# A change to a kernel

A Trainium2 kernel in Tile for eight cores. Each change is traced through the code before it is run; then its result is given, and at the end why.

## The inputs

From the reference program:

~~~python
kernel_name = 'mk_decoder_postln_d1_seqx_r4_0be323'
~~~

The reference program's inputs, by name, type and shape, before any split over the cores:

~~~text
x: bfloat16 [16, 256, 256]
ctx_1024: bfloat16 [16, 256, 256]
L0_attn_A: bfloat16 [256]
L0_attn_B: bfloat16 [256, 256]
L0_attn_W: bfloat16 [256, 256]
L0_attn_b: bfloat16 [256]
L0_xattn_Wq: bfloat16 [256, 256]
L0_xattn_bq: bfloat16 [256]
L0_xattn_Wk: bfloat16 [256, 256]
L0_xattn_bk: bfloat16 [256]
L0_xattn_Wv: bfloat16 [256, 256]
L0_xattn_bv: bfloat16 [256]
L0_xattn_Wo: bfloat16 [256, 256]
L0_xattn_bo: bfloat16 [256]
L0_ffn_router_w1: bfloat16 [256, 128]
L0_ffn_router_w2: bfloat16 [128, 16]
L0_ffn_w1: bfloat16 [16, 256, 512]
L0_ffn_w2: bfloat16 [16, 256, 512]
L0_ffn_w3: bfloat16 [16, 512, 256]
~~~

## The kernel

This version passes the check below.

~~~python
import numpy as np
import ml_dtypes
from contextlib import ExitStack
from types import SimpleNamespace
import concourse.bass as bass
from concourse import mybir
F32 = mybir.dt.float32
BF16 = mybir.dt.bfloat16
I32 = mybir.dt.int32
ACT = mybir.ActivationFunctionType
ALU = mybir.AluOpType
PSUM = bass.MemoryType.PSUM
WIN = 50
QW = 178
NPM = 5
def input_shard_spec():
    ax = ("core_a", "core_b", "hbm")
    return {"x": (ax, None, None), "ctx_1024": (ax, None, None)}
def _consts():
    pos = np.arange(256, dtype=np.float64)
    inv = 1.0 / 10000.0 ** (np.arange(0, 16, 2) / 16.0)
    fr = pos[None, :] * np.concatenate([inv, inv])[:, None]
    sgn = np.where(np.arange(16) < 8, -1.0, 1.0)[:, None]
    cos, sin = np.cos(fr), np.sin(fr) * sgn
    tabq = np.tile(np.concatenate([cos, sin], 0) / 4.0, (4, 1))
    tabkc = np.tile(cos, (8, 1))
    tabks = np.tile(sin, (8, 1))
    k = np.arange(128)[:, None]
    q = np.arange(256)[None, :]
    m0 = (np.abs(q - k) <= WIN).astype(np.float64)
    m1 = (np.abs(q - k - 128) <= WIN).astype(np.float64)
    ex = np.zeros((128, 2, 128))
    for hf in range(2):
        for j in range(4):
            for i in range(32):
                ex[(hf * 4 + j) * 16 + i % 16, hf, j * 32 + i] = 1
    iota = np.tile(np.arange(256)[None, :], (128, 1))
    parts = [np.eye(128), tabq, tabkc, tabks, m0, m1, ex.reshape(128, 256), iota]
    return np.concatenate(parts, 1).astype(ml_dtypes.bfloat16)
def _body(kx, safe):
    with ExitStack() as st:
        tc, nc, ins, out = kx.tc, kx.tc.nc, kx.ins, kx.out
        cb, cf, ti = kx.cb, kx.cf, kx.ti
        PE, DVE, SC, GP = nc.tensor, nc.vector, nc.scalar, nc.gpsimd
        cp = st.enter_context(tc.tile_pool(name="cp", bufs=1))
        wp = st.enter_context(tc.tile_pool(name="wp", bufs=1))
        rp = st.enter_context(tc.tile_pool(name="rp", bufs=2))
        psB = st.enter_context(tc.tile_pool(name="psB", bufs=2, space=PSUM))
        psC = st.enter_context(tc.tile_pool(name="psC", bufs=1, space=PSUM))
        est = ExitStack()
        ps = SimpleNamespace(E=est.enter_context(tc.tile_pool(name="psE", bufs=4, space=PSUM, reuse_waits="tile")))
        def pA2():
            return ps.A.tile([128, 1024], F32, tag="A", name="psA2")
        def pA(dt=F32):
            if ps.E is None:
                v = pA2()[:, 0:512]
            else:
                v = ps.E.tile([128, 512], F32, tag="E", name="psE1")[:]
            return v if dt == F32 else v.bitcast(BF16)
        def pB(dt=F32):
            t = psB.tile([128, 512], F32, tag="B", name="psB1")
            return t[:] if dt == F32 else t[:].bitcast(BF16)
        cd = psC.tile([128, 1024], F32, name="cd")
        def pD(dt=F32):
            v = cd[:, 512:1024]
            return v if dt == F32 else v.bitcast(BF16)
        cbt = cp.tile([128, 1920], BF16, name="cbt")
        def shared(tag, nm, kb=4):
            return cp.tile([128, kb * 512], BF16, tag=tag, name=nm)
        s5 = shared("S5", "xcn")
        xn = s5[:, 0:1024].rearrange("p (a b) -> p a b", a=4)
        cn = s5[:, 1024:2048].rearrange("p (a b) -> p a b", a=4)
        wn = {}
        s1 = shared("S1", "wn1")
        s3 = shared("S3", "wn2")
        s2 = shared("S2", "wtr")
        s4 = shared("S4", "xcT")
        s6 = shared("S6", "vaug")
        s7 = shared("S7", "kqcat", 9)
        def part(t, i, a=2):
            return t[:, i * 512:(i + 1) * 512].rearrange("p (a b) -> p a b", a=a)
        for i, n in enumerate(("L0_attn_B", "L0_attn_W", "L0_xattn_Wq", "L0_xattn_Wk")):
            wn[n] = part(s1, i)
        for i, n in enumerate(("L0_xattn_Wv", "L0_xattn_Wo")):
            wn[n] = part(s3, i)
        rows = cp.tile([1, 6, 256], BF16, name="rows")
        cft = cp.tile([128, 130], F32, name="cft")
        tit = cp.tile([64, 128], I32, name="tit")
        rw1 = cp.tile([128, 2, 128], BF16, name="rw1")
        rw2 = cp.tile([128, 16], BF16, name="rw2")
        def wload(eng, n):
            eng.dma_start(out=wn[n], in_=ins[n][:, :].rearrange("(j p) f -> p j f", p=128))
        def xload(b):
            nc.sync.dma_start(out=xn[:, 2 * b:2 * b + 2, :], in_=ins["x"][b].rearrange("(h p) d -> p h d", p=128))
        xload(0)
        nc.scalar.dma_start(out=cbt[:, 0:128], in_=cb[:, 0:128])
        wload(nc.sync, "L0_attn_B")
        nc.scalar.dma_start(out=cn, in_=ins["ctx_1024"][:, :, :].rearrange("b (h p) d -> p (b h) d", p=128))
        for i, n in enumerate(("L0_attn_A", "L0_xattn_bk", "L0_attn_b", "L0_xattn_bq", "L0_xattn_bv", "L0_xattn_bo")):
            nc.gpsimd.dma_start(out=rows[0:1, i, :], in_=ins[n][:].rearrange("(o d) -> o d", o=1))
        wload(nc.sync, "L0_attn_W")
        xload(1)
        wload(nc.scalar, "L0_xattn_Wk")
        wload(nc.sync, "L0_xattn_Wq")
        nc.scalar.dma_start(out=cbt[:, 128:], in_=cb[:, 128:])
        wload(nc.sync, "L0_xattn_Wv")
        nc.sync.dma_start(out=cft[:], in_=cf[:, :])
        wload(nc.sync, "L0_xattn_Wo")
        nc.sync.dma_start(out=rw1[:], in_=ins["L0_ffn_router_w1"][:, :].rearrange("(j p) f -> p j f", p=128))
        nc.sync.dma_start(out=rw2[:], in_=ins["L0_ffn_router_w2"][:, :])
        nc.sync.dma_start(out=tit[:], in_=ti[:, :])
        wg = []
        for g in range(4):
            wt = wp.tile([128, 12288], BF16, name=f"wt{g}")
            v = (wt[:, 0:4096].rearrange("p (e j f) -> p e j f", e=4, j=2),
                 wt[:, 4096:8192].rearrange("p (e j f) -> p e j f", e=4, j=2),
                 wt[:, 8192:12288].rearrange("p (e j f) -> p e j f", e=4, j=4))
            wg.append(v)
            for t, n in zip(v, ("L0_ffn_w1", "L0_ffn_w2", "L0_ffn_w3")):
                nc.sync.dma_start(out=t, in_=ins[n][g * 4:(g + 1) * 4].rearrange("e (j p) f -> p e j f", p=128))
        o = 128
        ident = cbt[:, 0:128]
        tabq = cbt[:, o:o + 256]; o += 256
        tabkc = cbt[:, o:o + 256]; o += 256
        tabks = cbt[:, o:o + 256]; o += 256
        mask = cbt[:, o:o + 512]; o += 512
        expand = cbt[:, o:o + 256]; o += 256
        iota = cbt[:, o:o + 256]
        identf = cft[:, 0:128]
        ones = cp.tile([1, 256], BF16, name="ones")
        DVE.memset(ones[:], 1.0)
        onec = cp.tile([128, 1], BF16, name="onec")
        DVE.memset(onec[:], 1.0)
        mhalf = cp.tile([128, 2], F32, name="mhalf")
        DVE.memset(mhalf[:], -0.5)
        vaug = s6[:].rearrange("p (a h i) -> p a h i", a=4, i=32)
        DVE.memset(vaug[:, :, :, 16:17], 1.0)
        rw2f = cp.tile([128, 32], F32, name="rw2f")
        DVE.memset(rw2f[:], 0.0)
        nb = cp.tile([64, 2], F32, name="nb")
        DVE.memset(nb[:], 0.0)
        pms = []
        def warm(n):
            wz = pms[0][:, 0:512]
            for _ in range(n):
                PE.matmul(cd[:, 0:512], wz[:, 0:128], wz, start=True, stop=True)
        for i in range(NPM):
            pm = cp.tile([128, 1336], BF16, name=f"pm{i}")
            pms.append(pm)
            if i == 0:
                DVE.memset(pm[:, 0:512], 0.0)
            DVE.memset(pm[:].rearrange("p (u x) -> p u x", u=2)[:, :, QW:334], 0.0)
        xT = s4[:, 0:1024].rearrange("p (a b) -> p a b", a=2)
        cT = s4[:, 1024:2048].rearrange("p (a b) -> p a b", a=2)
        def tr_act(src, dst, b, cpy, pool=None):
            p = (pool or pA)(BF16)
            for d in range(2):
                for t in range(2):
                    PE.transpose(p[:, d * 256 + t * 128:d * 256 + (t + 1) * 128], src[:, b * 2 + t, d * 128:(d + 1) * 128], ident)
            cpy(dst[:, :, b * 256:(b + 1) * 256], p[:, 0:512].rearrange("p (d t) -> p d t", d=2))
        def tr_w(n):
            p = pA(BF16)
            for k in range(2):
                for j in range(2):
                    PE.transpose(p[:, k * 256 + j * 128:k * 256 + (j + 1) * 128], wn[n][:, j, k * 128:(k + 1) * 128], ident)
            return p[:, 0:512]
        flat = lambda t: t.rearrange("p a b -> p (a b)")
        BT = part(s2, 0)
        WT = part(s2, 1)
        cols = cp.tile([128, 10], F32, name="cols")
        bperm = cp.tile([1, 16, 32], BF16, name="bperm")
        bks = cp.tile([1, 16, 16], BF16, name="bks")
        def acols():
            pcol = pD()
            PE.matmul(pcol[:, 0:1], rows[:, 0, 0:128], ones[0:1, 0:1], start=True, stop=True)
            PE.matmul(pcol[:, 1:2], rows[:, 0, 128:256], ones[0:1, 0:1], start=True, stop=True)
            DVE.tensor_copy(cols[:, 0:2], pcol[:, 0:2])
        hT = cp.tile([128, 2, 512], BF16, name="hT")
        def ssm_u(b):
            cs = slice(b * 256, (b + 1) * 256)
            pu = pB()
            for n in range(2):
                for k in range(2):
                    PE.matmul(pu[:, n * 256:(n + 1) * 256], BT[:, k, n * 128:(n + 1) * 128], xT[:, k, cs], start=(k == 0), stop=(k == 1))
            return pu
        def scan(b, pu, ns=(0, 1)):
            cs = slice(b * 256, (b + 1) * 256)
            for n in ns:
                DVE.tensor_tensor_scan(hT[:, n, cs], cols[:, n:n + 1].broadcast_to([128, 256]),
                                       pu[:, n * 256:(n + 1) * 256], 0.0, ALU.mult, ALU.add)
        def rstd_of(mv, nm):
            ve = rp.tile([128, 2], F32, name="ve" + nm, tag="ve")
            r = rp.tile([128, 2], F32, name="rstd" + nm, tag="rstd")
            GP.tensor_scalar(ve[:], mv[:, :, 1], 1e-5, None, ALU.add)
            GP.tensor_tensor(r[:], ve[:], mhalf[:], ALU.pow)
            return r
        x1t = cp.tile([128, 1024], F32, tag="S8", name="x1")
        x1 = x1t[:].rearrange("p (a b) -> p a b", a=4)
        x1T = cp.tile([128, 2, 512], BF16, name="x1T")
        def ln1_a(b):
            py = pB()
            for h in range(2):
                t = 2 * b + h
                pys = py[:, h * 256:(h + 1) * 256]
                PE.matmul(pys, ones[0:1, 0:128], rows[0:1, 2, :], start=(h == 0), stop=False, skip_group_check=True)
                PE.matmul(pys, ident, xn[:, t, :], start=False, stop=False, skip_group_check=True)
            return py
        def ln1_b(b, py):
            mv = rp.tile([128, 2, 2], F32, name="mv1", tag="mv")
            for n in range(2):
                for h in range(2):
                    t = 2 * b + h
                    PE.matmul(py[:, h * 256:(h + 1) * 256], hT[:, n, t * 128:(t + 1) * 128], WT[:, n, :], start=False, stop=(n == 1), skip_group_check=True)
            for h in range(2):
                bs = rp.tile([128, 6], F32, name="bs", tag="bs", bufs=4)
                DVE.bn_stats(bs[:], py[:, h * 256:(h + 1) * 256])
                DVE.bn_aggr(mv[:, h, :], bs[:])
            return py, mv, rstd_of(mv, "1")
        def ln1_x(b, py, mv, r):
            for h in range(2):
                DVE.tensor_scalar(x1[:, 2 * b + h, :], py[:, h * 256:(h + 1) * 256], mv[:, h, 0:1], r[:, h:h + 1], ALU.subtract, ALU.mult)
        def ln1_c(b):
            pt = pB()
            for h in range(2):
                for d in range(2):
                    PE.transpose(pt[:, d * 256 + h * 128:d * 256 + (h + 1) * 128], x1[:, 2 * b + h, d * 128:(d + 1) * 128], identf)
            SC.copy(x1T[:, :, b * 256:(b + 1) * 256], pt.rearrange("p (d t) -> p d t", d=2))
        wkA = s2[:, 1024:1536].rearrange("p (k h i) -> p k h i", k=2, i=16)
        wkB = s2[:, 1536:2048].rearrange("p (k h i) -> p k h i", k=2, i=16)
        wq = cp.tile([128, 2, 16, 32], BF16, name="wq")
        wvT = part(s3, 2)
        woT = part(s3, 3)
        kr = cp.tile([128, 2, 512], BF16, name="kr")
        kcat = s7[:, 0:2048].rearrange("p (a b) -> p a b", a=4)
        qcat = s7[:, 2048:4096].rearrange("p (a b) -> p a b", a=4)
        def prep_k():
            hv = lambda i: rows[:, i, :].rearrange("o (h i) -> o h i", i=16)
            GP.tensor_copy(bks[:, :, 0:8], hv(1)[:, :, 8:16])
            GP.tensor_copy(bks[:, :, 8:16], hv(1)[:, :, 0:8])
            GP.tensor_copy(bperm[:, :, 0:16], hv(3))
            GP.tensor_copy(bperm[:, :, 16:24], hv(3)[:, :, 8:16])
            GP.tensor_copy(bperm[:, :, 24:32], hv(3)[:, :, 0:8])
            srcs = [bperm[:].rearrange("o h i -> o (h i)")[:, g * 128:(g + 1) * 128] for g in range(4)]
            srcs += [rows[:, 1, 0:128], rows[:, 1, 128:256]]
            srcs += [bks[:].rearrange("o h i -> o (h i)")[:, g * 128:(g + 1) * 128] for g in range(2)]
            return srcs
        def kqcols(srcs):
            pc = pD()
            for i, s in enumerate(srcs):
                PE.matmul(pc[:, i:i + 1], s, ones[0:1, 0:1], start=True, stop=True)
            DVE.tensor_copy(cols[:, 2:10], pc[:, 0:8])
        def prep_wk():
            pv = tr_w("L0_xattn_Wk").rearrange("p (k h i) -> p k h i", k=2, i=16)
            SC.copy(wkA, pv)
            SC.copy(wkB[:, :, :, 0:8], pv[:, :, :, 8:16])
            SC.copy(wkB[:, :, :, 8:16], pv[:, :, :, 0:8])
        def prep_q():
            pv = tr_w("L0_xattn_Wq").rearrange("p (k h i) -> p k h i", k=2, i=16)
            SC.copy(wq[:, :, :, 0:16], pv)
            SC.copy(wq[:, :, :, 16:24], pv[:, :, :, 8:16])
            SC.copy(wq[:, :, :, 24:32], pv[:, :, :, 0:8])
        def kproj(b, m):
            cs = slice(b * 256, (b + 1) * 256)
            p = pB() if b else pA()
            for i, wk in enumerate((wkA, wkB)):
                for k in range(2):
                    PE.matmul(p[:, i * 256:(i + 1) * 256], wk[:, k].rearrange("p h i -> p (h i)")[:, m * 128:(m + 1) * 128], cT[:, k, cs], start=(k == 0), stop=(k == 1))
            return p
        def kstt(b, m, p):
            cs = slice(b * 256, (b + 1) * 256)
            t1 = rp.tile([128, 256], BF16, name="t1", tag="t1")
            t2 = rp.tile([128, 256], BF16, name="t2", tag="t2")
            DVE.scalar_tensor_tensor(t1[:], p[:, 0:256], cols[:, 6 + m:7 + m], tabkc, ALU.add, ALU.mult)
            DVE.scalar_tensor_tensor(t2[:], p[:, 256:512], cols[:, 8 + m:9 + m], tabks, ALU.add, ALU.mult)
            DVE.tensor_tensor(kr[:, m, cs], t1[:], t2[:], ALU.add)
        def kexp(b, gg):
            cs = slice(b * 256, (b + 1) * 256)
            p = pB() if b else pA()
            for i in range(2):
                PE.matmul(p[:, i * 256:(i + 1) * 256], expand[:, i * 128:(i + 1) * 128], kr[:, gg, cs], start=True, stop=True)
            SC.copy(kcat[:, gg * 2:gg * 2 + 2, cs], p.rearrange("p (g t) -> p g t", g=2))
        def vproj(b):
            p = pB() if b else pA()
            for h in range(2):
                t = 2 * b + h
                ps = p[:, h * 256:(h + 1) * 256]
                for k in range(2):
                    PE.matmul(ps, cT[:, k, t * 128:(t + 1) * 128], wvT[:, k, :], start=(k == 0), stop=False)
                PE.matmul(ps, ones[0:1, 0:128], rows[0:1, 4, :], start=False, stop=True)
            SC.copy(vaug[:, 2 * b:2 * b + 2, :, 0:16], p.rearrange("p (t h i) -> p t h i", t=2, i=16))
        def qproj(b, gg):
            cs = slice(b * 256, (b + 1) * 256)
            p = pB()
            for i in range(2):
                g = gg * 2 + i
                for k in range(2):
                    PE.matmul(p[:, i * 256:(i + 1) * 256], wq[:, k, g * 4:(g + 1) * 4, :].rearrange("p h i -> p (h i)"), x1T[:, k, cs], start=(k == 0), stop=(k == 1))
            return p
        def qstt(b, gg, p):
            cs = slice(b * 256, (b + 1) * 256)
            for i in range(2):
                g = gg * 2 + i
                DVE.scalar_tensor_tensor(qcat[:, g, cs], p[:, i * 256:(i + 1) * 256], cols[:, 2 + g:3 + g], tabq, ALU.add, ALU.mult)
        attnT = cp.tile([128, 2, 512], BF16, name="attnT")
        pmi = [0]
        mband = bass.AP(tensor=mask.tensor, offset=mask.offset, ap=[mask.ap[0], [0, 2], [334, 2], [1, QW]])
        recs = cp.tile([128, 4, 16], F32, name="recs")
        mneg = cp.tile([128, 512], BF16, name="mneg")
        GP.tensor_scalar(mneg[:], mask, -1.0, 1e9, ALU.add, ALU.mult)
        mnegb = bass.AP(tensor=mneg[:].tensor, offset=mneg[:].offset, ap=[mneg[:].ap[0], [334, 2], [1, QW]])
        if safe:
            mbias = cp.tile([128, 512], F32, name="mbias")
            DVE.tensor_scalar(mbias[:], mask, -1.0, 1e9, ALU.add, ALU.mult)
        def safe_pm(b, i):
            pm = pms[pmi[0] % NPM]
            pmi[0] += 1
            c = b * 256
            for u in range(2):
                j = (i % 2) * 2 + u
                r = slice(32 * j, 32 * j + 32)
                for qt in range(2):
                    S = pA()
                    PE.matmul(S[:, 0:256], qcat[r, i // 2, c + qt * 128:c + (qt + 1) * 128], kcat[r, i // 2, c:c + 256], start=True, stop=True)
                    sm = rp.tile([128, 256], F32, name="sm", tag="th", bufs=1)
                    mx = rp.tile([128, 1], F32, name="mx", tag="mx")
                    e = rp.tile([128, 256], BF16, name="e", tag="t1")
                    DVE.tensor_tensor(sm[:], S[:, 0:256], mbias[:, qt * 256:(qt + 1) * 256], ALU.add)
                    DVE.tensor_reduce(mx[:], sm[:], mybir.AxisListType.X, ALU.max)
                    DVE.tensor_scalar(mx[:], mx[:], -1.0, None, ALU.mult)
                    SC.activation(e[:], sm[:], ACT.Exp, bias=mx[:, 0:1])
                    pt = pA(BF16)
                    for kt in range(2):
                        PE.transpose(pt[:, kt * 128:(kt + 1) * 128], e[:, kt * 128:(kt + 1) * 128], ident)
                    DVE.tensor_copy(pm[:, u * 668:u * 668 + 512].rearrange("p (k x) -> p k x", k=2)[:, :, qt * 128:(qt + 1) * 128],
                                    pt[:, 0:256].rearrange("p (k x) -> p k x", k=2))
            return pm
        pvb = {}
        def attn(b):
            c = b * 256
            pvs = pvb[b] = [pB(), pB()] if b else [cd[:, 0:512], cd[:, 512:1024]]
            blk = lambda t, w: t.rearrange("p (k w) -> p k w", w=w)[:, :, 0:QW]
            def scores(i):
                sc = pA2()[:]
                if b:
                    for u in range(2):
                        PE.matmul(sc[:, u * 512:(u + 1) * 512].rearrange("p (k w) -> p k w", k=2)[:, :, 0:QW], ident, mnegb,
                                  start=True, stop=False, skip_group_check=True)
                for kt in range(2):
                    for u in range(2):
                        j = (i % 2) * 2 + u
                        r = slice(32 * j, 32 * j + 32)
                        PE.matmul(sc[:, u * 512 + kt * 256:u * 512 + kt * 256 + QW], kcat[r, i // 2, c + kt * 128:c + (kt + 1) * 128],
                                  qcat[r, i // 2, c + 78 * kt:c + 78 * kt + QW], start=(b == 0), stop=True, skip_group_check=True)
                return sc
            def softm(sc):
                pm = pms[pmi[0] % NPM]
                pmi[0] += 1
                v = blk(pm[:], 334)
                SC.activation(v, blk(sc, 256), ACT.Exp)
                if not b:
                    v4 = v.rearrange("p (u k) w -> p u k w", u=2)
                    DVE.tensor_tensor(v4, v4, mband, ALU.mult)
                return pm
            def pv(i, pm):
                for u in range(2):
                    h = i * 2 + u
                    for qt in range(2):
                        for kt in range(2):
                            o_ = u * 668 + kt * 256 + qt * 128
                            PE.matmul(pvs[qt][:, h * 32:h * 32 + 17], pm[:, o_:o_ + 128],
                                      vaug[:, b * 2 + kt, h, 0:17], start=(kt == 0), stop=(kt == 1))
            pl = []
            for i in range(8):
                pl.append(safe_pm(b, i) if safe else softm(scores(i)))
                if i >= 2:
                    pv(i - 2, pl[i - 2])
                if i < 7:
                    yield
            pv(6, pl[6])
            pv(7, pl[7])
            yield
        def norm(b):
            c = b * 256
            pvs = pvb[b]
            p = pD(BF16) if b else cd[:, 0:512].bitcast(BF16)
            for qt in range(2):
                rec = recs[:, b * 2 + qt, :]
                at = rp.tile([128, 256], BF16, name="at", tag="at")
                v = pvs[qt].rearrange("p (h w) -> p h w", w=32)
                DVE.reciprocal(rec, v[:, :, 16])
                DVE.tensor_tensor(at[:].rearrange("p (h w) -> p h w", w=16), v[:, :, 0:16],
                                  rec.rearrange("p (h o) -> p h o", o=1).broadcast_to([128, 16, 16]), ALU.mult)
                for d in range(2):
                    PE.transpose(p[:, d * 256 + qt * 128:d * 256 + (qt + 1) * 128], at[:, d * 128:(d + 1) * 128], ident)
            SC.copy(attnT[:, :, c:c + 256], p[:, 0:512].rearrange("p (d t) -> p d t", d=2))
        x2 = cp.tile([128, 4, 256], F32, name="x2")
        x2b = cp.tile([128, 4, 256], BF16, name="x2b")
        def post_a(b):
            x2p = rp.tile([128, 2, 256], F32, name="x2p", tag="x2p")
            mv = rp.tile([128, 2, 2], F32, name="mv2", tag="mv")
            p = pD()
            for h in range(2):
                PE.matmul(p[:, h * 256:(h + 1) * 256], ones[0:1, 0:128], rows[0:1, 5, :], start=(h == 0), stop=False, skip_group_check=True)
            for h in range(2):
                t = 2 * b + h
                for d in range(2):
                    PE.matmul(p[:, h * 256:(h + 1) * 256], attnT[:, d, t * 128:(t + 1) * 128], woT[:, d, :], start=False, stop=(d == 1), skip_group_check=True)
            bss = []
            for h in range(2):
                t = 2 * b + h
                DVE.tensor_tensor(x2p[:, h, :], p[:, h * 256:(h + 1) * 256], x1[:, t, :], ALU.add)
                bs = rp.tile([128, 6], F32, name="bs", tag="bs", bufs=4)
                bss.append(bs)
                if h:
                    DVE.bn_stats(bss[0][:], x2p[:, 0, :])
            DVE.bn_stats(bss[1][:], x2p[:, 1, :])
            for h in range(2):
                DVE.bn_aggr(mv[:, h, :], bss[h][:])
            return x2p, mv, rstd_of(mv, "2")
        def post_b(b, x2p, mv, r):
            for h in range(2):
                t = 2 * b + h
                DVE.tensor_scalar(x2[:, t, :], x2p[:, h, :], mv[:, h, 0:1], r[:, h:h + 1], ALU.subtract, ALU.mult)
                GP.tensor_copy(x2b[:, t, :], x2[:, t, :])
            pt = pD()
            for h in range(2):
                for d in range(2):
                    PE.transpose(pt[:, d * 256 + h * 128:d * 256 + (h + 1) * 128], x2[:, 2 * b + h, d * 128:(d + 1) * 128], identf)
            hi = rp.tile([128, 512], BF16, name="hi", tag="hi")
            SC.copy(hi[:], pt)
            return pt, hi
        def post_c(b, pt, hi):
            lo = rp.tile([128, 512], BF16, name="lo", tag="lo")
            DVE.tensor_tensor(lo[:], pt, hi[:], ALU.subtract)
            return hi, lo
        def router_a(b, hi, lo):
            ph = pD()
            for i, t in enumerate((hi, lo)):
                for k in range(2):
                    PE.matmul(ph[:, 0:256], rw1[:, k, :], t[:, k * 256:(k + 1) * 256], start=(i == 0 and k == 0), stop=(i == 1 and k == 1))
            th = rp.tile([128, 256], F32, name="th", tag="th", bufs=1)
            SC.activation(th[:], ph[:, 0:256], ACT.Tanh, scale=0.5)
            return ph, th
        def router_b(b, ph, th):
            sh = rp.tile([128, 256], F32, name="sh", tag="sh", bufs=1)
            DVE.scalar_tensor_tensor(sh[:], th[:], 1.0, ph[:, 0:256], ALU.add, ALU.mult)
            pl = pD()
            for hf in range(2):
                PE.matmul(pl[hf * 32:hf * 32 + 32, 0:128], rw2f[:], sh[:, hf * 128:(hf + 1) * 128], start=True, stop=True)
            return pl
        def topk(b, pl):
            lv = rp.tile([64, 192], F32, name="lv", tag="lv")
            lw = rp.tile([64, 128], F32, name="lw", tag="lw")
            tk[b] = lv
            DVE.scalar_tensor_tensor(lv[:, 0:128].bitcast(I32), pl[0:64, 0:128].bitcast(I32), -256, tit[:], ALU.bitwise_and, ALU.bitwise_or)
            cur = lv[:, 0:128]
            for r in range(8):
                v = lv[:, 128 + 8 * r:136 + 8 * r]
                DVE.max(v, cur)
                if r < 7:
                    DVE.match_replace(lw[:], v, cur, -3.0e38)
                    cur = lw[:]
                yield
        tk = {}
        def merge(b):
            lv = tk[b]
            M = rp.tile([16, 64], F32, name="M", tag="M")
            h1 = lv[32:48, 128:192]
            rev = bass.AP(tensor=h1.tensor, offset=h1.offset + 63, ap=[h1.ap[0], [-1, 64]])
            DVE.tensor_tensor(M[:], lv[0:16, 128:192], rev, ALU.max)
            ii = rp.tile([16, 64], I32, name="ii", tag="ii")
            idx = rp.tile([16, 64], BF16, name="idx", tag="idx")
            DVE.tensor_scalar(ii[:], M[:].bitcast(I32), 255, None, ALU.bitwise_and)
            DVE.tensor_copy(idx[:], ii[:])
            return M, idx
        def weights(b, M):
            lv = tk[b]
            sc = -0.5 if b else -1.0
            mx = rp.tile([16, 1], F32, name="mx", tag="mx1")
            DVE.tensor_tensor(mx[:], lv[0:16, 128:129], lv[32:48, 128:129], ALU.max)
            DVE.tensor_scalar(nb[0:16, b:b + 1], mx[:], sc, None, ALU.mult)
            DVE.tensor_scalar(nb[32:48, b:b + 1], mx[:], sc, None, ALU.mult)
            eL = rp.tile([64, 128], F32, name="eL", tag="eL", bufs=1)
            eM = rp.tile([16, 64], F32, name="eM", tag="eM", bufs=1)
            fn = ACT.Tanh if b else ACT.Exp
            SC.activation(eM[:], M[:], fn, bias=nb[0:16, b:b + 1], scale=-sc)
            SC.activation(eL[:], lv[:, 0:128], fn, bias=nb[:, b:b + 1], scale=-sc)
            if b:
                dL = rp.tile([64, 128], F32, name="dL", tag="dL", bufs=1)
                for t, n in ((eM, 16), (eL, 64)):
                    d = dL[0:n, 0:t[:].shape[1]]
                    DVE.tensor_scalar(d, t[:], -1.0, 1.0, ALU.mult, ALU.add)
                    DVE.reciprocal(d, d)
                    DVE.scalar_tensor_tensor(t[:], t[:], 1.0, d, ALU.add, ALU.mult)
            Z = rp.tile([64, 1], F32, name="Z", tag="Z")
            S = rp.tile([16, 2], F32, name="S", tag="S")
            DVE.tensor_reduce(S[:, 0:1], eM[:], mybir.AxisListType.X, ALU.add)
            DVE.tensor_reduce(Z[:], eL[:], mybir.AxisListType.X, ALU.add)
            DVE.tensor_tensor(S[:, 1:2], Z[0:16, :], Z[32:48, :], ALU.add)
            DVE.scalar_tensor_tensor(S[:, 0:1], S[:, 1:2], 1e-9, S[:, 0:1], ALU.mult, ALU.add)
            DVE.reciprocal(S[:, 0:1], S[:, 0:1])
            wv = rp.tile([16, 64], BF16, name="wv", tag="wv")
            DVE.tensor_scalar(wv[:], eM[:], S[:, 0:1], None, ALU.mult)
            return wv
        XTs, PTs = [], []
        Zl = []
        Ps = {}
        def gather_a(b, idx, eg):
            if eg == 0:
                XTs.append(shared("S1" if b == 0 else "S3", f"XT{b}")[:].rearrange("p (d e c) -> p d e c", d=2, e=16))
                Ps[b] = shared("S5", f"P{b}")[:].rearrange("p (d e c) -> p d e c", d=2, e=16)
            P = Ps[b]
            pi = pD()
            for e in range(8):
                ee = eg * 8 + e
                PE.matmul(pi[:, e * 64:(e + 1) * 64], ident[0:16, ee:ee + 1].broadcast_to([16, 128]), idx[:], start=True, stop=True)
            ib = rp.tile([128, 512], BF16, name="ib", tag="ib", bufs=2)
            SC.copy(ib[:], pi)
            for hf in range(2):
                DVE.tensor_scalar(P[:, hf, eg * 8:(eg + 1) * 8, :].rearrange("p e c -> p (e c)"), ib[:], cft[:, 128 + hf:129 + hf], None, ALU.is_equal)
        def gather_b(b, eg, cps):
            P, XT = Ps[b], XTs[b]
            if b == 0:
                pa = pA2()
            for dt in range(2):
                pg = pB() if b else pa[:, dt * 512:(dt + 1) * 512]
                for hf in range(2):
                    PE.matmul(pg, x2b[:, b * 2 + hf, dt * 128:(dt + 1) * 128],
                              P[:, hf, eg * 8:(eg + 1) * 8, :].rearrange("p e c -> p (e c)"), start=(hf == 0), stop=(hf == 1))
                cps[dt](XT[:, dt, eg * 8:(eg + 1) * 8, :].rearrange("p e c -> p (e c)"), pg)
        def pt_cols(b, idx, wv):
            pc = pD()
            for i, t in enumerate((idx, wv)):
                for par in range(2):
                    PE.matmul(pc[par * 64:(par + 1) * 64, i * 8:(i + 1) * 8], t[:], ident[0:16, par:16:2], start=True, stop=True)
            wc = rp.tile([128, 16], F32, name="wc", tag="wc")
            DVE.tensor_copy(wc[:], pc[:, 0:16])
            PTt = cp.tile([128, 1024], F32, tag="S8", name="PT1")[:].bitcast(BF16) if b else shared("S4", "PT0")[:]
            PTs.append(PTt.rearrange("p (e c) -> p e c", e=8))
            return wc
        def pt_build(b, wc, p_, eng):
            eng.tensor_scalar(PTs[b][:, p_, :], iota, wc[:, p_:p_ + 1], wc[:, 8 + p_:9 + p_], ALU.is_equal, ALU.mult)
        def ffn(b, hooks):
            XT = XTs[b]
            acc = cd[:, 0:512]
            Zt = shared("S6", f"Z{b}")[:].rearrange("p (e c) -> p e c", e=8)
            hhs = {}
            def combine(p_):
                for hf in range(2):
                    PE.matmul(acc[:, hf * 256:(hf + 1) * 256], PTs[b][:, p_, hf * 128:(hf + 1) * 128], Zt[:, p_],
                              start=(p_ == 0 and hf == 0), stop=(p_ == 7), skip_group_check=True)
            def gv(p_):
                w1, w2, w3 = wg[p_ // 2]
                pa = pA2()
                pg, pv = pa[:, 0:512], pa[:, 512:1024]
                for w, pp in ((w1, pg), (w2, pv)):
                    for i in range(2):
                        e = 2 * p_ + i
                        for ft in range(4):
                            for dt in range(2):
                                PE.matmul(pp[:, i * 256 + ft * 64:i * 256 + (ft + 1) * 64], w[:, e % 4, dt, ft * 128:(ft + 1) * 128], XT[:, dt, e, :],
                                          start=(dt == 0), stop=(dt == 1))
                sg = rp.tile([128, 512], BF16, name="sg", tag="sg", bufs=3)
                SC.activation(sg[:], pg, ACT.Silu)
                hh = hhs[p_] = rp.tile([128, 8, 64], BF16, name="hh", tag="hh", bufs=3)
                DVE.tensor_tensor(hh[:].rearrange("p a b -> p (a b)"), pv, sg[:], ALU.mult)
            def yz(p_):
                w3, hh = wg[p_ // 2][2], hhs[p_]
                py = pB()
                for ft in range(4):
                    for i in range(2):
                        e = 2 * p_ + i
                        PE.matmul(py[i * 64:(i + 1) * 64, 0:256], hh[:, i * 4 + ft, :], w3[:, e % 4, ft, :], start=(ft == 0), stop=(ft == 3))
                SC.copy(Zt[:, p_], py[:, 0:256])
            for p_ in range(8):
                gv(p_)
                if p_ >= 1:
                    yz(p_ - 1)
                if p_ >= 2:
                    combine(p_ - 2)
                for h in hooks.get(p_, ()):
                    h()
            yz(7)
            combine(6)
            combine(7)
            return acc
        def tail(b, acc):
            chk = b == 0 and not safe
            W = 514 if chk else 512
            fin = cp.tile([128, W], BF16, name=f"fin{b}")
            if chk:
                ok = rp.tile([128, 64], F32, name="ok", tag="ok")
                okc = rp.tile([128, 1], F32, name="okc", tag="okc")
                sf = recs[:].rearrange("p a b -> p (a b)")
                DVE.tensor_scalar(ok[:], sf, 1e25, None, ALU.is_lt)
                DVE.scalar_tensor_tensor(ok[:], sf, 1e-30, ok[:], ALU.is_gt, ALU.mult)
                DVE.tensor_reduce(okc[:], ok[:], mybir.AxisListType.X, ALU.min)
                DVE.tensor_copy(fin[:, 512:514], okc[:, 0:1].broadcast_to([128, 2]))
            x3p = rp.tile([128, 2, 256], F32, name="x3p", tag="x2p")
            mv = rp.tile([128, 2, 2], F32, name="mv3", tag="mv")
            for h in range(2):
                DVE.tensor_tensor(x3p[:, h, :], acc[:, h * 256:(h + 1) * 256], x2[:, 2 * b + h, :], ALU.add)
                bs = rp.tile([128, 6], F32, name="bs", tag="bs", bufs=4)
                DVE.bn_stats(bs[:], x3p[:, h, :])
                DVE.bn_aggr(mv[:, h, :], bs[:])
            r = rstd_of(mv, "3")
            for h in range(2):
                DVE.tensor_scalar(fin[:, h * 256:(h + 1) * 256], x3p[:, h, :], mv[:, h, 0:1], r[:, h:h + 1], ALU.subtract, ALU.mult)
            evt = shared("S7", "every0", 9) if b == 0 else wp.tile([128, 12288], BF16, tag="wt0", name="every1")
            ev = evt[:, 0:8 * W].rearrange("p (r f) -> p r f", r=8)
            with tc.collective(replica_groups=[list(range(8))], shared_outs=[ev], sems=1) as cc:
                (recv,) = cc.sems
                cc.remote_dma_broadcast_einops(ev, fin[:], remote_sem=recv, repeat="R p f -> S p R f")
                cc.wait_inc(recv, 16, acquire=[ev])
            for h, eng in ((0, nc.sync), (1, nc.scalar if b else nc.sync)):
                eng.dma_start(out=out[:, :, :].rearrange("(r b) (h p) d -> b h p r d", r=8, p=128)[b, h],
                              in_=ev[:, :, h * 256:(h + 1) * 256])
            return ev
        def check(ev):
            okr = rp.tile([128, 1], BF16, name="okr", tag="okr")
            DVE.tensor_reduce(okr[:], ev[:, :, 512], mybir.AxisListType.X, ALU.min)
            po = pD()
            PE.matmul(po[0:1, 0:1], okr[:], onec[:], start=True, stop=True)
            DVE.tensor_copy(kx.okn[:], po[0:1, 0:1])
        E = mybir.EngineType
        st.enter_context(tc.manual_schedule(engines={E.PE, E.Activation, E.DVE}))
        step = lambda g: next(g, None)
        warm(5)
        tr_act(xn, xT, 0, DVE.tensor_copy)
        warm(2)
        DVE.tensor_copy(flat(BT), tr_w("L0_attn_B"))
        acols()
        pu = ssm_u(0)
        SC.copy(flat(WT), tr_w("L0_attn_W"))
        tr_act(cn, cT, 0, SC.copy)
        scan(0, pu)
        py = ln1_a(0)
        srcs = prep_k()
        prep_wk()
        l0 = ln1_b(0, py)
        kqcols(srcs)
        kp0 = kproj(0, 0)
        prep_q()
        kp1 = kproj(0, 1)
        kstt(0, 0, kp0)
        ln1_x(0, *l0)
        SC.copy(flat(wvT), tr_w("L0_xattn_Wv"))
        kexp(0, 0)
        ln1_c(0)
        kstt(0, 1, kp1)
        vproj(0)
        tr_act(xn, xT, 1, DVE.tensor_copy)
        q0 = qproj(0, 0)
        q1 = qproj(0, 1)
        kexp(0, 1)
        qstt(0, 0, q0)
        tr_act(cn, cT, 1, DVE.tensor_copy)
        qstt(0, 1, q1)
        pu = ssm_u(1)
        pw = tr_w("L0_xattn_Wo")
        DVE.tensor_copy(flat(woT), pw)
        est.close()
        ps.E = None
        ps.A = st.enter_context(tc.tile_pool(name="psA", bufs=2, space=PSUM, reuse_waits="tile"))
        DVE.tensor_scalar(rw2f[:, 0:16], rw2[:], 0.5, None, ALU.mult)
        g = attn(0)
        step(g)
        step(g)
        scan(1, pu, (0,))
        step(g)
        scan(1, pu, (1,))
        step(g)
        py = ln1_a(1)
        step(g)
        l1 = ln1_b(1, py)
        step(g)
        step(g)
        step(g)
        kp0 = kproj(1, 0)
        norm(0)
        ln1_x(1, *l1)
        ln1_c(1)
        pa0 = post_a(0)
        kstt(1, 0, kp0)
        kp1 = kproj(1, 1)
        pb0 = post_b(0, *pa0)
        kexp(1, 0)
        kstt(1, 1, kp1)
        pc0 = post_c(0, *pb0)
        ra0 = router_a(0, *pc0)
        q0 = qproj(1, 0)
        kexp(1, 1)
        rb0 = router_b(0, *ra0)
        qstt(1, 0, q0)
        q1 = qproj(1, 1)
        tkg = topk(0, rb0)
        step(tkg)
        qstt(1, 1, q1)
        vproj(1)
        g = attn(1)
        for i in range(6):
            step(g)
            step(tkg)
        step(tkg)
        step(tkg)
        M, idx = merge(0)
        gather_a(0, idx, 0)
        step(g)
        gather_a(0, idx, 1)
        step(g)
        gather_b(0, 0, (SC.copy, DVE.tensor_copy))
        norm(1)
        gather_b(0, 1, (SC.copy, DVE.tensor_copy))
        wv = weights(0, M)
        wc0 = pt_cols(0, idx, wv)
        pt_build(0, wc0, 0, DVE)
        pt_build(0, wc0, 1, DVE)
        V = SimpleNamespace()
        def h0():
            V.pa = post_a(1)
            for p_ in range(2, 5):
                pt_build(0, wc0, p_, DVE)
        def h1():
            V.pb = post_b(1, *V.pa)
            for p_ in range(5, 8):
                pt_build(0, wc0, p_, DVE)
        def h2():
            V.ra = router_a(1, *post_c(1, *V.pb))
        def h3():
            V.tk = topk(1, router_b(1, *V.ra))
            step(V.tk)
        def rounds(n):
            def f():
                for _ in range(n):
                    step(V.tk)
            return f
        def h5():
            V.M, V.idx = merge(1)
            gather_a(1, V.idx, 0)
        def h6():
            gather_b(1, 0, (SC.copy, SC.copy))
            gather_a(1, V.idx, 1)
        def h7():
            gather_b(1, 1, (SC.copy, SC.copy))
        acc = ffn(0, {0: [h0], 1: [h1], 2: [h2], 3: [h3, rounds(2)], 4: [rounds(4)], 5: [rounds(1), h5], 6: [h6], 7: [h7]})
        ev0 = tail(0, acc)
        wv = weights(1, V.M)
        wc1 = pt_cols(1, V.idx, wv)
        for p_ in range(8):
            pt_build(1, wc1, p_, GP)
        acc = ffn(1, {})
        tail(1, acc)
        if not safe:
            check(ev0)
def kernel(tc, ins, outs):
    nc = tc.nc
    cb_np = _consts()
    cb = nc.inline_tensor(cb_np, name="cb")
    cf_np = np.zeros((128, 130), np.float32)
    cf_np[:, :128] = np.eye(128)
    cf_np[:, 128] = np.arange(128)
    cf_np[:, 129] = np.arange(128) + 128
    cf = nc.inline_tensor(cf_np, name="cf")
    ti = nc.inline_tensor((np.arange(128, dtype=np.int32)[None, :] + 128 * (np.arange(64, dtype=np.int32)[:, None] >= 32)).astype(np.int32), name="ti")
    kx = SimpleNamespace(tc=tc, ins=ins, out=outs[0], cb=cb, cf=cf, ti=ti)
    with tc.tile_pool(name="gp", bufs=1) as gp:
        kx.okn = gp.tile([1, 1], I32, name="okn")
        _body(kx, False)
        n = nc.values_load(kx.okn[:], min_val=0, max_val=128)
        with tc.If(n < 128, preferred_fallthrough_block=False):
            _body(kx, True)
~~~

## The check

Each version is built for the chip and then run in the instruction-level simulator with its race detector on. The run must end, and the outputs must be finite and agree with the reference within bounds. A version can fail by a data race, a semaphore race, a deadlock, NaN or inf, wrong values, a read of memory that it has not written, or a refusal by the build. The simulator fills memory that was never written with NaN and refuses most reads of bytes that still belong to an earlier tile. Tile gives a tile its slot at its first write; tiles of one tag take their slots in the order in which the code first writes them, while other ready work may be reordered; a deadlock over slots is found when the kernel is built. The race detector takes semaphore waits and drains, with what follows from them, as order. Queue order serves between TensorE's matmuls and transposes, except in the row-tile case below; on another engine it does not order a compute instruction's write after an earlier compute instruction's read, whatever the distance. It also counts as data races, when nothing orders them, two engines on one PSUM bank and 32-partition quadrant, reads included; two matmuls from different row tiles of one tiling mode into one bank and quadrant; and two Pool instructions in which different Q7 cores both read or both write the same 16 partitions, the cores being counted from each operand's start partition. A wait on an engine's compute instruction covers its earlier compute instructions. Most reads of SBUF or PSUM bytes last written under another tensor's name are refused, padding included.

## Change 1, to the kernel above

~~~diff
--- before.py
+++ after.py
@@ -140,10 +140,10 @@
         nb = cp.tile([64, 2], F32, name="nb")
         DVE.memset(nb[:], 0.0)
         pms = []
-        def warm(n):
-            wz = pms[0][:, 0:512]
+        def warm(n, dst=None, src=None):
+            wz = cbt[:, 128:640] if src is None else src
             for _ in range(n):
-                PE.matmul(cd[:, 0:512], wz[:, 0:128], wz, start=True, stop=True)
+                PE.matmul(cd[:, 0:512] if dst is None else dst, wz[:, 0:128], wz, start=True, stop=True, skip_group_check=True)
         for i in range(NPM):
             pm = cp.tile([128, 1336], BF16, name=f"pm{i}")
             pms.append(pm)
@@ -264,12 +264,20 @@
             p = pB() if b else pA()
             for i, wk in enumerate((wkA, wkB)):
                 for k in range(2):
-                    PE.matmul(p[:, i * 256:(i + 1) * 256], wk[:, k].rearrange("p h i -> p (h i)")[:, m * 128:(m + 1) * 128], cT[:, k, cs], start=(k == 0), stop=(k == 1))
+                    PE.matmul(p[:, i * 256:(i + 1) * 256], wk[:, k].rearrange("p h i -> p (h i)")[:, m * 128:(m + 1) * 128], cT[:, k, cs], start=(k == 0), stop=(k == 1 and not b))
+                if b:
+                    br = bks[:].rearrange("o h i -> o (h i)") if i else rows[:, 1, :]
+                    PE.matmul(p[:, i * 256:(i + 1) * 256], br[:, m * 128:(m + 1) * 128], ones[:], start=False, stop=True)
             return p
         def kstt(b, m, p):
             cs = slice(b * 256, (b + 1) * 256)
             t1 = rp.tile([128, 256], BF16, name="t1", tag="t1")
             t2 = rp.tile([128, 256], BF16, name="t2", tag="t2")
+            if b:
+                GP.tensor_tensor(t1[:], p[:, 0:256], tabkc, ALU.mult)
+                GP.tensor_tensor(t2[:], p[:, 256:512], tabks, ALU.mult)
+                GP.tensor_tensor(kr[:, m, cs], t1[:], t2[:], ALU.add)
+                return
             DVE.scalar_tensor_tensor(t1[:], p[:, 0:256], cols[:, 6 + m:7 + m], tabkc, ALU.add, ALU.mult)
             DVE.scalar_tensor_tensor(t2[:], p[:, 256:512], cols[:, 8 + m:9 + m], tabks, ALU.add, ALU.mult)
             DVE.tensor_tensor(kr[:, m, cs], t1[:], t2[:], ALU.add)
@@ -294,12 +302,17 @@
             for i in range(2):
                 g = gg * 2 + i
                 for k in range(2):
-                    PE.matmul(p[:, i * 256:(i + 1) * 256], wq[:, k, g * 4:(g + 1) * 4, :].rearrange("p h i -> p (h i)"), x1T[:, k, cs], start=(k == 0), stop=(k == 1))
+                    PE.matmul(p[:, i * 256:(i + 1) * 256], wq[:, k, g * 4:(g + 1) * 4, :].rearrange("p h i -> p (h i)"), x1T[:, k, cs], start=(k == 0), stop=(k == 1 and not b))
+                if b:
+                    PE.matmul(p[:, i * 256:(i + 1) * 256], bperm[:].rearrange("o h i -> o (h i)")[:, g * 128:(g + 1) * 128], ones[:], start=False, stop=True)
             return p
         def qstt(b, gg, p):
             cs = slice(b * 256, (b + 1) * 256)
             for i in range(2):
                 g = gg * 2 + i
+                if b:
+                    GP.tensor_tensor(qcat[:, g, cs], p[:, i * 256:(i + 1) * 256], tabq, ALU.mult)
+                    continue
                 DVE.scalar_tensor_tensor(qcat[:, g, cs], p[:, i * 256:(i + 1) * 256], cols[:, 2 + g:3 + g], tabq, ALU.add, ALU.mult)
         attnT = cp.tile([128, 2, 512], BF16, name="attnT")
         pmi = [0]
@@ -341,6 +354,7 @@
             blk = lambda t, w: t.rearrange("p (k w) -> p k w", w=w)[:, :, 0:QW]
             def scores(i):
                 sc = pA2()[:]
+                warm(1, sc[:, 0:512])
                 if b:
                     for u in range(2):
                         PE.matmul(sc[:, u * 512:(u + 1) * 512].rearrange("p (k w) -> p k w", k=2)[:, :, 0:QW], ident, mnegb,
@@ -625,15 +639,17 @@
         E = mybir.EngineType
         st.enter_context(tc.manual_schedule(engines={E.PE, E.Activation, E.DVE}))
         step = lambda g: next(g, None)
-        warm(5)
+        wz0 = pms[0][:, 0:512]
+        warm(5, None, wz0)
         tr_act(xn, xT, 0, DVE.tensor_copy)
-        warm(2)
+        warm(2, None, wz0)
         DVE.tensor_copy(flat(BT), tr_w("L0_attn_B"))
         acols()
         pu = ssm_u(0)
         SC.copy(flat(WT), tr_w("L0_attn_W"))
         tr_act(cn, cT, 0, SC.copy)
         scan(0, pu)
+        tr_act(xn, xT, 1, DVE.tensor_copy)
         py = ln1_a(0)
         srcs = prep_k()
         prep_wk()
@@ -641,63 +657,66 @@
         kqcols(srcs)
         kp0 = kproj(0, 0)
         prep_q()
+        pu = ssm_u(1)
         kp1 = kproj(0, 1)
         kstt(0, 0, kp0)
         ln1_x(0, *l0)
-        SC.copy(flat(wvT), tr_w("L0_xattn_Wv"))
         kexp(0, 0)
+        pw = tr_w("L0_xattn_Wv")
         ln1_c(0)
+        SC.copy(flat(wvT), pw)
         kstt(0, 1, kp1)
-        vproj(0)
-        tr_act(xn, xT, 1, DVE.tensor_copy)
         q0 = qproj(0, 0)
         q1 = qproj(0, 1)
+        qstt(0, 0, q0)
         kexp(0, 1)
-        qstt(0, 0, q0)
-        tr_act(cn, cT, 1, DVE.tensor_copy)
+        vproj(0)
+        tr_act(cn, cT, 1, SC.copy)
         qstt(0, 1, q1)
-        pu = ssm_u(1)
         pw = tr_w("L0_xattn_Wo")
-        DVE.tensor_copy(flat(woT), pw)
         est.close()
         ps.E = None
         ps.A = st.enter_context(tc.tile_pool(name="psA", bufs=2, space=PSUM, reuse_waits="tile"))
+        g = attn(0)
+        step(g)
+        step(g)
+        scan(1, pu, (0,))
+        step(g)
+        DVE.tensor_copy(flat(woT), pw)
+        scan(1, pu, (1,))
+        step(g)
         DVE.tensor_scalar(rw2f[:, 0:16], rw2[:], 0.5, None, ALU.mult)
-        g = attn(0)
-        step(g)
-        step(g)
-        scan(1, pu, (0,))
-        step(g)
-        scan(1, pu, (1,))
         step(g)
         py = ln1_a(1)
+        kp0 = kproj(1, 0)
+        kstt(1, 0, kp0)
+        step(g)
+        step(g)
         step(g)
         l1 = ln1_b(1, py)
-        step(g)
-        step(g)
-        step(g)
-        kp0 = kproj(1, 0)
         norm(0)
+        kp1 = kproj(1, 1)
         ln1_x(1, *l1)
+        pa0 = post_a(0)
         ln1_c(1)
-        pa0 = post_a(0)
-        kstt(1, 0, kp0)
-        kp1 = kproj(1, 1)
+        kstt(1, 1, kp1)
+        kexp(1, 0)
+        q0 = qproj(1, 0)
+        warm(4)
+        qstt(1, 0, q0)
         pb0 = post_b(0, *pa0)
-        kexp(1, 0)
-        kstt(1, 1, kp1)
+        q1 = qproj(1, 1)
+        kexp(1, 1)
+        vproj(1)
+        warm(3)
         pc0 = post_c(0, *pb0)
+        qstt(1, 1, q1)
+        g = attn(1)
+        step(g)
         ra0 = router_a(0, *pc0)
-        q0 = qproj(1, 0)
-        kexp(1, 1)
+        step(g)
         rb0 = router_b(0, *ra0)
-        qstt(1, 0, q0)
-        q1 = qproj(1, 1)
         tkg = topk(0, rb0)
-        step(tkg)
-        qstt(1, 1, q1)
-        vproj(1)
-        g = attn(1)
         for i in range(6):
             step(g)
             step(tkg)
@@ -705,12 +724,11 @@
         step(tkg)
         M, idx = merge(0)
         gather_a(0, idx, 0)
-        step(g)
+        warm(2)
         gather_a(0, idx, 1)
-        step(g)
         gather_b(0, 0, (SC.copy, DVE.tensor_copy))
+        gather_b(0, 1, (SC.copy, DVE.tensor_copy))
         norm(1)
-        gather_b(0, 1, (SC.copy, DVE.tensor_copy))
         wv = weights(0, M)
         wc0 = pt_cols(0, idx, wv)
         pt_build(0, wc0, 0, DVE)
~~~

### Trace

1. The hunks in the diff's order.
 - `warm(n, dst=None, src=None)`: the default source becomes `cbt[:, 128:640]`, the destination stays `cd[:, 0:512]` or a given slice, and `skip_group_check=True` is added.
 - `kproj`: for b=1 it adds a K=1 bias matmul from `rows[:, 1, :]` or `bks` against `ones`, and moves `stop`.
 - `kstt`: for b=1 it uses three `GP.tensor_tensor`; two of them take `p[:, 0:256]` and `p[:, 256:512]`.
 - `qproj`: for b=1 it adds a bias matmul from `bperm`.
 - `qstt`: for b=1 it uses `GP.tensor_tensor` with `p[:, i * 256:(i + 1) * 256]`.
 - `scores`: adds `warm(1, sc[:, 0:512])`.
 - Schedule: `wz0` feeds the first warms; `tr_act(xn, xT, 1)`, `ssm_u(1)`, the Wv copy, `vproj(0)`, the `woT` copy, `kproj(1, 0)`, router and gather steps move; `warm(4)`, `warm(3)`, `warm(2)` write into `cd`.

2. First `warm`. `wz0 = pms[0][:, 0:512]` is written by `DVE.memset(pm[:, 0:512], 0.0)` for i=0, before the call. `warm(5, None, wz0)` takes `src` as the third argument and `dst` None, so it writes `cd[:, 0:512]`. Shapes are 128x128 stationary and 128x512 moving, one bank. Same bytes as in the earlier code.

3. Default source. `cbt[:, 128:640]` is loaded by `nc.scalar.dma_start(out=cbt[:, 128:], in_=cb[:, 128:])`, under the name `cbt`, before any default `warm`. The table holds cos and sin values, finite. Every later `warm` without `src` therefore reads written bytes.

4. `kproj(1, m)`: which operands does the bias matmul take? `rows[:, 1, :]` is [1, 256], sliced to [1, 128]; `ones[:]` is [1, 256]; the output is [128, 256]. For i=1, `bks` flattened is [1, 256], sliced by m*128. `bks` is written in `prep_k`, called before `kproj(1, 0)`. Trips: i=0 k=0 has start True, k=1 has start False and stop False, then the bias has stop True. For i=1, start True clears the whole 2 KiB bank's bits, but the i=0 half is already complete, so no later accumulation there is lost. Values: column bias becomes a row added through the PE, equal to `cols[:, 6 + m]` and `cols[:, 8 + m]`.

5. `kstt(1, m, p)`: on which memory does `p` lie? `kproj` has `p = pB() if b else pA()`, and `pB` returns `psB.tile([128, 512], F32, tag="B", name="psB1")`, whose pool is opened with `space=PSUM`. So `GP.tensor_tensor(t1[:], p[:, 0:256], tabkc, ALU.mult)` gives `nc.gpsimd` a PSUM operand. `GP = nc.gpsimd` is set by `PE, DVE, SC, GP = nc.tensor, nc.vector, nc.scalar, nc.gpsimd`, so this is not an `nc.any` op that could be routed elsewhere. The Trainium skill's page "PSUM — Partial Sum Buffer" states that GpSimd can neither read nor write PSUM, and that any GpSimd op with a PSUM operand fails the compiler back end's verifier. Is there a copy to SBUF in between? `kp0 = kproj(1, 0)` is followed directly by `kstt(1, 0, kp0)`; nothing is copied. The operand is illegal.

6. Is the line reached? The body is traced with `_body(kx, False)`, and `kstt(1, 0, kp0)` is unconditional in it; `if b:` is true at b=1. `kstt(1, 1, kp1)` repeats it, and the safe body traces it again. The refusal does not depend on any schedule.

7. `qstt(1, gg, p)`: `qproj` has `p = pB()`, again PSUM. `GP.tensor_tensor(qcat[:, g, cs], p[:, i * 256:(i + 1) * 256], tabq, ALU.mult)` has the same fault, four times over gg and i.

8. The third op in `kstt`, `kr[:, m, cs]` from `t1` and `t2`, is all SBUF, 128 partitions, bf16; the cores keep their own 16 partitions. No fault of its own.

9. `scores` with `warm(1, sc[:, 0:512])`: does it spoil the sums? The warm matmul sets bits and data on the first bank of `sc`. At b=1 the next write has `start=True` on each bank, clearing the bits, and the kt, u matmuls accumulate. At b=0 each score matmul has `start=True` (`start=(b == 0)`) and overwrites its 178 columns. The exp reads only `blk(sc, 256)`, columns 0 to 177 of each block, all overwritten. At b=0 score matmuls with r starting at 32*j run on different row tiles: u=0 goes to one bank, u=1 to the other, as the code already had it. The warm matmul is a full 128-row one in the same bank, ahead of a 32-row one; that is a change of tiling mode, and the check names only row tiles of one mode as a race.

10. `warm(4)`, `warm(3)`, `warm(2)` write `cd[:, 0:512]`. At b=0 `pvs` is `cd[:, 0:512], cd[:, 512:1024]`, and `norm(0)` precedes `warm(4)` with its transposes in `cd[:, 0:512]` read by `SC.copy` into `attnT`. `cd` is one tile, so the warm write after that copy is a tracked dependency. `pD` is the other bank. In the second batch `pvs` are `pB` tiles, so `warm(2)` overwrites nothing live; `acc` of `ffn` comes later and starts with `start=True`.

11. Slots of tag "E", bufs=4, and tag "B", bufs=2. With `pu = ssm_u(1)` holding a B slot from before `kp1 = kproj(0, 1)` until `scan(1, pu, ...)`, the B sequence is pu0, py0, pu1, ln1_c's pt, q0, q1, then `ln1_a(1)`. Does q1 need pu1's slot? If slots alternate strictly, pt takes py0's place after `ln1_x(0)`, q0 follows pt once `SC.copy` into `x1T` is done, and q1 follows q0 only after `qstt(0, 0, q0)`, which is written after `q1 = qproj(0, 1)` on another engine and does not wait on q1. One free slot suffices and no cycle appears there.
 Later, `py = ln1_a(1)` takes one slot and `kproj(1, 0)` the other, which the GpSimd reads are to free. `l1` is held until `ln1_x`, and `kp1` takes the slot kp0 left. No cycle is seen.

12. `pw = tr_w("L0_xattn_Wo")` is followed by `est.close()`, while `DVE.tensor_copy(flat(woT), pw)` now comes after the psA pool opens and after two `step(g)`. psE has 4 banks and psA 2 slots of 2 banks. psA's second tile may cover the bank of `pw`, whose last reader is on DVE and traced after the pool was closed. Whether the builder refuses an access to a tile after its pool closes, or whether `reuse_waits="tile"` covers this reader, is not in the printed lines. A possible fault, left open.

13. Weighing. Step 12 is possible and rests on unseen builder behaviour. Steps 5 and 7 hold on every schedule: a GpSimd instruction with a PSUM input, refused before any run. The forecast is that the build refuses the version at the `GP.tensor_tensor` on `p` in `kstt` for b=1.

Verdict before the run: the build refuses it (chance of passing: 3 in 100).

### Result

The version was refused by the build.

~~~text
ValueError: I-468 (InstTensorTensor): ins[0], tensor 'psB1_459', is in PSUM, which the Pool engine (nc.gpsimd) cannot read or write, and the compiler refuses it. Issue this instruction on nc.vector or nc.scalar, or give it a tensor in SBUF
~~~

## Trying a fix

Steps 5 and 7: 'psB1_459' is a `psB` tile used as `p` by Pool at b=1. A repair can supply an engine that reads PSUM: `nc.vector`. Step 12's open point is mended too: `psA` can only reuse `psE`'s four banks, and the `woT` copy follows two DVE mask multiplies.

~~~diff
--- before.py
+++ after.py
@@ -275,6 +275,6 @@
             t2 = rp.tile([128, 256], BF16, name="t2", tag="t2")
             if b:
-                GP.tensor_tensor(t1[:], p[:, 0:256], tabkc, ALU.mult)
-                GP.tensor_tensor(t2[:], p[:, 256:512], tabks, ALU.mult)
+                DVE.tensor_tensor(t1[:], p[:, 0:256], tabkc, ALU.mult)
+                DVE.tensor_tensor(t2[:], p[:, 256:512], tabks, ALU.mult)
                 GP.tensor_tensor(kr[:, m, cs], t1[:], t2[:], ALU.add)
                 return
@@ -312,5 +312,5 @@
                 g = gg * 2 + i
                 if b:
-                    GP.tensor_tensor(qcat[:, g, cs], p[:, i * 256:(i + 1) * 256], tabq, ALU.mult)
+                    DVE.tensor_tensor(qcat[:, g, cs], p[:, i * 256:(i + 1) * 256], tabq, ALU.mult)
                     continue
                 DVE.scalar_tensor_tensor(qcat[:, g, cs], p[:, i * 256:(i + 1) * 256], cols[:, 2 + g:3 + g], tabq, ALU.add, ALU.mult)
@@ -675,4 +675,5 @@
         qstt(0, 1, q1)
         pw = tr_w("L0_xattn_Wo")
+        DVE.tensor_copy(flat(woT), pw)
         est.close()
         ps.E = None
@@ -683,5 +684,4 @@
         scan(1, pu, (0,))
         step(g)
-        DVE.tensor_copy(flat(woT), pw)
         scan(1, pu, (1,))
         step(g)
~~~

Every PSUM read in the batch-1 K and Q paths is now on DVE, and Pool keeps only the SBUF sum. The `woT` copy ends before `psE` closes, so no score tile waits on a later DVE instruction. The new DVE reads stand before each next use of their two B slots. The remaining risk is `q1` at b=0, whose slot is freed by the later `qstt(0, 0, q0)` while `pu` keeps the other; no cycle shows there, so a pass is likelier than not. Chance of passing: 77 in 100.

The patched version deadlocked.

~~~text
concourse.bass_interp.DeadlockException: Deadlock detected!
Tile every0_3954 (needed by I-3955, InstRemoteDMABroadcastHostgenTriggerAnt from kernel.py::625) is waiting for a slot of tag 'S7' of pool 'cp' (bufs=1); all of that tag's slots are held by kqcat_1951.
Tile sm_2897 (needed by I-2900, InstTensorTensor from kernel.py::340) is waiting for a slot of tag 'th' of pool 'rp' (bufs=1); all of that tag's slots are held by th_2893.
If the tiles on a line above must be live at the same time, raise bufs= for their tag or give some of them another tag.
Core 0, ins I-2901, InstTensorReduce from kernel.py::341 deadlocked waiting for instruction I-2900, InstTensorTensor from kernel.py::340 to complete in instruction I-2901
Core 0, ins I-2902, InstTensorScalarPtr from kernel.py::342 deadlocked waiting for instruction I-2901, InstTensorReduce from kernel.py::341 to complete in instruction I-2902
[cut]
~~~

### A second try, on top of the first

The PSUM refusal is gone; a deadlock that it hid now shows. `sm_2897` waits for the only slot of tag 'th', held by `th_2893`. `sm` belongs to `safe_pm`, so this is the safe body. Change 1 put `step(g)` of `attn(1)` between `router_a(0, *pc0)` and `router_b(0, *ra0)`. In DVE's fixed order the write of `sm` then precedes the write of `sh`, the last reader of `th`. DVE waits for a slot that only its own later instruction frees. The 'S7' line, with `every0_3954` waiting for `kqcat_1951`, is likely a consequence, since the attention never ends. The message is cut. A repair can put `th`'s reader before the next `sm`. Moving that one step behind `router_b` does it in no extra SBUF, where a tag of its own would take 1 KiB per partition.

~~~diff
--- before.py
+++ after.py
@@ -715,6 +715,6 @@
         step(g)
         ra0 = router_a(0, *pc0)
-        step(g)
         rb0 = router_b(0, *ra0)
+        step(g)
         tkg = topk(0, rb0)
         for i in range(6):
~~~

The 'th' slot now passes from the first step's last `sm` to `th` and to the next `sm`, each reader queued before the next writer. The first step still stands between `post_c` and `router_a`, and `attn(1)` still gets eight steps. The router logits wait in `cd` until the first `topk` step; a score step writes only `ps.A` tiles and does not touch them. Left is a fault in later code that the deadlock hid, such as a race; the trace shows none. Chance of passing: 84 in 100.

The patched version passed the check.

The pass confirms the `th` ordering and shows no cycle at `q1`; the patched version was not run on a chip. It cures both reported faults but returns the PSUM products to DVE and gives up the score step between the router stages. The `woT` move was never tested alone. The first try's "two DVE mask multiplies" is wrong: three `step(g)` give three. Its "Every PSUM read in the batch-1 K and Q paths is now on DVE" is wrong too: `kexp` still reads its PSUM tile with `SC.copy`. The second try's "a score step writes only `ps.A` tiles" is too narrow: the last step before the first `topk` step also runs `pv(0, ...)`, which writes a `psB` tile; it does not touch the logits in `cd` either.

## Why change 1 failed

The Pool engine can neither read nor write PSUM: the message says so, as does the Trainium skill's PSUM page. Before the change `DVE.scalar_tensor_tensor` read these tiles, which DVE may do.

The second rule: on an engine with a fixed order, the first write of a tile must not wait for a slot that is freed only once a later instruction of that engine has run. Before the change no step of `attn(1)` stood between `router_a(0, ...)` and `router_b(0, ...)`.

On a chip. The build refuses this version, so no program exists and nothing reaches a chip.

The trace in hindsight. Steps 5 and 6 decided the refusal; step 7 found the same fault in `qstt`.

Step 11 is false at "If slots alternate strictly, pt takes py0's place ... q0 follows pt": in strict alternation the order pu0, py0, pu1, pt, q0 puts q0 on pu1's slot, freed only by `scan(1, pu, (1,))`, after three `step(g)`. Its closure needs freed slots to be reused, and the patched version, which keeps `ssm_u(1)` there, passed. The step followed tags "E" and "B" only; the deadlock lay in 'th', which no step traced.

Step 12 is false at "after two `step(g)`": the `woT` copy follows three. Its doubt was not run by itself, since the first try moved the copy before `est.close()`.

To carry over. When elementwise work moves from `nc.vector` to `nc.gpsimd`, trace every operand back to the pool it was allocated from; any operand that lies in a PSUM pool is refused. When steps are interleaved anew, follow every tag whose slots are shared, those with bufs=1 first, in each body that the schedule serves.
